# A change to a kernel

A Trainium2 kernel in Tile for eight cores. Each change is traced through the code before it is run; then its result is given, and at the end why.

## The inputs

From the reference program:

~~~python
kernel_name = 'mk_seq_preln_d1_jaxref_r4_cc7249'
~~~

The reference program's inputs, by name, type and shape, before any split over the cores:

~~~text
L0_attn_x: bfloat16 [16, 512, 256]
L0_attn_Wq: bfloat16 [256, 256]
L0_attn_bq: bfloat16 [256]
L0_attn_Wk: bfloat16 [256, 256]
L0_attn_bk: bfloat16 [256]
L0_attn_Wv: bfloat16 [256, 256]
L0_attn_bv: bfloat16 [256]
L0_attn_Wo: bfloat16 [256, 256]
L0_ffn_router_w: bfloat16 [8, 256]
L0_ffn_router_b: bfloat16 [8]
L0_ffn_temperature: bfloat16 [1]
L0_ffn_wg: bfloat16 [8, 256, 512]
L0_ffn_wp: bfloat16 [8, 256, 512]
L0_ffn_wo: bfloat16 [8, 512, 256]
~~~

## The kernel

This version passes the check below.

~~~python
from concourse import bass, mybir
from concourse.masks import make_identity
from concourse.libnrt import PhysicalAddress, get_dma_mask_from_physical, logical_to_physical_core_id
FP = mybir.dt.float32
BF = mybir.dt.bfloat16
U32 = mybir.dt.uint32
A = mybir.ActivationFunctionType
O = mybir.AluOpType
X = mybir.AxisListType.X
CAP = 192
def input_shard_spec():
    return {"L0_attn_x": (("core_a", "core_b", "hbm"), None, None)}
def kernel(tc, ins, outs):
    nc = tc.nc
    v, s, g_, pe = nc.vector, nc.scalar, nc.gpsimd, nc.tensor
    x = ins["L0_attn_x"]
    out = outs[0]
    ALL = [list(range(8))]
    with tc.sbuf_pool(name="const", bufs=1) as cp, tc.sbuf_pool(name="work", bufs=2) as wp_, \
            tc.psum_pool(name="pm", bufs=2) as pm:
        ES = {mybir.EngineType.PE, mybir.EngineType.Activation, mybir.EngineType.DVE}
        ordered = tc.manual_schedule(engines=ES | {mybir.EngineType.Pool})
        ordered.__enter__()
        early = tc.manual_schedule(engines={mybir.EngineType.SP})
        early.__enter__()
        xs = cp.tile([128, 8, 256], BF, name="xs")
        wn = {}
        for nm in ("k", "q"):
            wn[nm] = cp.tile([128, 2, 256], BF, name="wn" + nm)
        def ldx(eng, c0, n):
            b = c0 // 4
            eng.dma_start(out=xs[:, c0:c0 + n, :], in_=x[b].rearrange("(c p) e -> p c e", p=128)[:, c0 - 4 * b:c0 - 4 * b + n, :])
        def ldw(eng, t, nm):
            eng.dma_start(out=t[:], in_=ins[nm][:, :].rearrange("(c p) e -> p c e", p=128))
        ldx(nc.sync, 0, 2)
        ldx(s, 2, 2)
        ldw(nc.sync, wn["q"], "L0_attn_Wq")
        ldw(s, wn["k"], "L0_attn_Wk")
        wv_n = cp.tile([128, 2, 256], BF, name="wvn")
        bqk = cp.tile([4, 2, 4, 32], BF, name="bqk")
        bv = cp.tile([128, 256], BF, name="bv")
        ident = cp.tile([128, 128], BF, name="ident")
        make_identity(nc, ident[:])
        halfc = cp.tile([128, 4], FP, name="halfc")
        g_.memset(halfc[:], -0.5)
        v.memset(bqk[:], 0.0)
        for k, nm in enumerate(("q", "k")):
            nc.sync.dma_start(out=bqk[:, k, :, 0:16], in_=ins["L0_attn_b" + nm][:].rearrange("(g i d) -> g i d", g=4, i=4))
        ldw(nc.sync, wv_n, "L0_attn_Wv")
        warm = cp.tile([128, 4], FP, name="warm")
        s.activation(warm[:], halfc[:], A.Exp)
        nc.sync.dma_start(out=bv[:], in_=ins["L0_attn_bv"][:].partition_broadcast(128))
        ldx(nc.sync, 4, 4)
        wo_n = cp.tile([128, 2, 256], BF, name="won")
        nc.sync.dma_start(out=wo_n[:], in_=ins["L0_attn_Wo"][:, :].rearrange("(c p) e -> p c e", p=128))
        rb = cp.tile([128, 8], BF, name="rb")
        nc.sync.dma_start(out=rb[:], in_=ins["L0_ffn_router_b"][:].partition_broadcast(128))
        tmp = cp.tile([128, 1], BF, name="tmp")
        nc.sync.dma_start(out=tmp[:], in_=ins["L0_ffn_temperature"][:].partition_broadcast(128))
        rw_n = cp.tile([8, 256], BF, name="rwn")
        nc.sync.dma_start(out=rw_n[:], in_=ins["L0_ffn_router_w"][:, :])
        xrT = []
        for b in range(2):
            t = cp.tile([128, 2, 512], BF, name=f"xrT{b}")
            nc.sync.dma_start_transpose(out=t[:], in_=x[b])
            xrT.append(t)
        wg = cp.tile([128, 8, 2, 512], BF, name="wg")
        wpp = cp.tile([128, 8, 2, 512], BF, name="wpp")
        wo = cp.tile([128, 8, 4, 256], BF, name="wo")
        for e in range(8):
            nc.sync.dma_start(out=wg[:, e], in_=ins["L0_ffn_wg"][e].rearrange("(c p) f -> p c f", p=128))
            nc.sync.dma_start(out=wpp[:, e], in_=ins["L0_ffn_wp"][e].rearrange("(c p) f -> p c f", p=128))
            nc.sync.dma_start(out=wo[:, e], in_=ins["L0_ffn_wo"][e].rearrange("(c p) f -> p c f", p=128))
        ind = cp.tile([128, 4], FP, name="ind")
        sel4 = ident[:].rearrange("p (a b) -> p a b", a=4)
        augq = cp.tile([128, 512], BF, name="augq")
        augk = cp.tile([128, 512], BF, name="augk")
        v.memset(augq[:], 0.0)
        wT = {}
        for nm in ("k", "q"):
            wT[nm] = cp.tile([128, 2, 16, 32], BF, name="wT" + nm)
            v.memset(wT[nm][:, :, :, 16:32], 0.0)
        for r in (16, 17, 18):
            v.tensor_reduce(ind[:, r - 16:r - 15], sel4[:, :, r], X, O.add)
        v.tensor_scalar(augk[:], augq[:], ind[:, 2:3], None, O.add)
        v.tensor_copy(augq[:, 0:1], ind[:, 0:1])
        v.tensor_copy(augq[:, 511:512], ind[:, 1:2])
        v.tensor_scalar(augk[:, 511:512], ind[:, 0:1], -4.0e9, ind[:, 2:3], O.mult, O.add)
        v.tensor_scalar(augk[:, 0:1], ind[:, 1:2], -4.0e9, ind[:, 2:3], O.mult, O.add)
        aug = {"q": augq, "k": augk}
        bqkf = {nm: cp.tile([128, 4], FP, name=f"bf{nm}") for nm in ("q", "k")}
        identf = cp.tile([128, 128], FP, name="identf")
        ones = cp.tile([128, 128], FP, name="ones")
        onesb = cp.tile([128, 128], BF, name="onesb")
        io8i = cp.tile([128, 8], mybir.dt.int32, name="io8i")
        io8 = cp.tile([128, 8], FP, name="io8")
        base8 = cp.tile([128, 8], FP, name="base8")
        triu = cp.tile([128, 128], BF, name="triu")
        ioci = cp.tile([128, CAP], mybir.dt.int32, name="ioci")
        ioc = cp.tile([128, CAP], BF, name="ioc")
        def late_consts():
            for b in range(2):
                g_.memset(vA[b][:, :, :, 16:17], 1.0)
            g_.memset(onesb[:], 1.0)
            g_.tensor_copy(identf[:], ident[:])
            g_.memset(ones[:], 1.0)
            g_.iota(io8i[:], pattern=[[1, 8]], base=0, channel_multiplier=0)
            g_.tensor_copy(io8[:], io8i[:])
            g_.tensor_scalar(base8[:], io8[:], float(CAP), None, O.mult)
            g_.memset(triu[:], 1.0)
            g_.affine_select(out=triu[:], in_=triu[:], pattern=[[1, 128]], base=0, channel_multiplier=-1, compare_op=O.is_gt, fill=0.0)
            g_.iota(ioci[:], pattern=[[1, CAP]], base=0, channel_multiplier=0)
            g_.tensor_copy(ioc[:], ioci[:])
        invT = cp.tile([128, 1], FP, name="invT")
        sumrw = cp.tile([128, 8], FP, name="sumrw")
        rwT = cp.tile([128, 2, 8], BF, name="rwT")
        woT = cp.tile([128, 2, 272], BF, name="woT")
        wvT = cp.tile([128, 2, 256], BF, name="wvT")
        def mm(shape, dt=FP, nm="mm"):
            return pm.tile(list(shape), dt, name=nm, tag="mm")
        def prep_qk(nm, eng):
            pt = mm([128, 2, 256], BF)
            for c in range(2):
                for f in range(2):
                    pe.transpose(pt[:, c, 128 * f:128 * f + 128], wn[nm][:, f, 128 * c:128 * c + 128], ident[:])
            src = pt[:].rearrange("p c (h d) -> p c h d", h=16)
            (s.copy if eng is s else v.tensor_copy)(wT[nm][:, :, :, 0:16], src)
        def prep_v():
            pt = mm([128, 2, 256], BF)
            for c in range(2):
                for f in range(2):
                    pe.transpose(pt[:, c, 128 * f:128 * f + 128], wv_n[:, f, 128 * c:128 * c + 128], ident[:])
            v.tensor_copy(wvT[:], pt[:])
        def prep_o():
            pt = mm([128, 2, 256], BF)
            for c in range(2):
                for f in range(2):
                    pe.transpose(pt[:, c, 128 * f:128 * f + 128], wo_n[:, f, 128 * c:128 * c + 128], ident[:])
            v.tensor_copy(woT[:, :, 0:256], pt[:])
            ptr = mm([128, 2, 8], BF)
            for c in range(2):
                pe.transpose(ptr[:, c, :], rw_n[:, 128 * c:128 * c + 128], ident[0:8, 0:8])
            v.tensor_copy(rwT[:], ptr[:])
        def prep_r():
            pM = mm([128, 3, 8])
            for c in range(2):
                for f in range(2):
                    pe.matmul(pM[:, c, :], wo_n[:, f, 128 * c:128 * c + 128], rwT[:, f, :], start=f == 0, stop=f == 1)
            for f in range(2):
                pe.matmul(pM[:, 2, :], onesb[:], rwT[:, f, :], start=f == 0, stop=f == 1)
            mh = wp_.tile([128, 2, 8], FP, name="mh")
            v.tensor_copy(woT[:, :, 256:264], pM[:, 0:2, :])
            v.tensor_copy(mh[:], woT[:, :, 256:264])
            v.tensor_tensor(woT[:, :, 264:272], pM[:, 0:2, :], mh[:], O.subtract)
            v.tensor_copy(sumrw[:], pM[:, 2, :])
            v.tensor_scalar(invT[:], tmp[:], 0.1, None, O.max)
            v.reciprocal(invT[:], invT[:])
        def lnstats(src):
            st = wp_.tile([128, 4, 6], FP, name="st")
            mv = wp_.tile([128, 4, 2], FP, name="mv")
            rs = wp_.tile([128, 4], FP, name="rs")
            for c in range(4):
                v.bn_stats(st[:, c, :], src[:, c, :])
                v.bn_aggr(mv[:, c, :], st[:, c, :])
            g_.tensor_scalar(rs[:], mv[:, :, 1], 1e-5, None, O.add)
            g_.tensor_tensor(rs[:], rs[:], halfc[:], O.pow)
            return mv, rs
        def lnapply(src, dst, mv, rs, eng):
            for c in range(4):
                eng.tensor_scalar(dst[:, c, :], src[:, c, :], mv[:, c, 0:1], rs[:, c:c + 1], O.subtract, O.mult)
        def tr_tok(src, dst, copy):
            pt = mm([128, 2, 512], BF)
            for e in range(2):
                for c in range(4):
                    pe.transpose(pt[:, e, 128 * c:128 * c + 128], src[:, c, 128 * e:128 * e + 128], ident[:])
            copy(dst[:], pt[:])
        ap_cm = tc.sbuf_pool(name="att", bufs=1)
        ap_ = ap_cm.__enter__()
        qT, kT, vA, xT1 = [], [], [], []
        for b in range(2):
            qT.append(ap_.tile([128, 4, 512], BF, name=f"qt{b}"))
            kT.append(ap_.tile([128, 4, 512], BF, name=f"kt{b}"))
            va = ap_.tile([128, 4, 16, 17], BF, name=f"va{b}")
            vA.append(va)
            xT1.append(ap_.tile([128, 2, 512], BF, name=f"xT{b}"))
        def ln1(b, eng):
            xn = ap_.tile([128, 4, 256], BF, name="xn", bufs=1)
            src = xs[:, 4 * b:4 * b + 4]
            lnapply(src, xn, *lnstats(src), eng)
            return xn
        def qk(b, gi, nm, cuts=(0, 512)):
            dst = qT[b] if nm == "q" else kT[b]
            ps = mm([128, 512])
            for c in range(2):
                pe.matmul(ps[:], wT[nm][:, c, 4 * gi:4 * gi + 4, :].rearrange("p a b -> p (a b)"), xT1[b][:, c, :], start=c == 0, stop=c == 1)
            for lo, hi in zip(cuts, cuts[1:]):
                v.scalar_tensor_tensor(dst[:, gi, lo:hi], ps[:, lo:hi], bqkf[nm][:, gi:gi + 1], aug[nm][:, lo:hi], O.add, O.add)
        def vproj(b, t2):
            ps = mm([128, 2, 256])
            for t in range(2):
                for c in range(2):
                    pe.matmul(ps[:, t, :], xT1[b][:, c, 128 * (2 * t2 + t):128 * (2 * t2 + t) + 128], wvT[:, c, :], start=c == 0, stop=c == 1)
            v.tensor_tensor(vA[b][:, 2 * t2:2 * t2 + 2, :, 0:16], ps[:].rearrange("p t (h d) -> p t h d", h=16),
                            bv[:].rearrange("p (h d) -> p h d", h=16).unsqueeze(1).to_broadcast([128, 2, 16, 16]), O.add)
        mine = [cp.tile([128, 1024], BF, name=f"mine{b}") for b in range(2)]
        rcp = cp.tile([128, 2, 4, 2, 8], FP, name="rcp")
        attk = [cp.tile([128, 4, 256], BF, name=f"attk{b}") for b in range(2)]
        def scores(u, pr):
            b, gi, kc = u
            ps = psc.tile([128, 2, 512], FP, name="ps", tag="ps")
            for j in range(2):
                r = 32 * (2 * pr + j)
                pe.matmul(ps[:, j, :], kT[b][r:r + 32, gi, 128 * kc:128 * kc + 128], qT[b][r:r + 32, gi, :],
                          start=True, stop=True, tile_position=(r, 0))
            return ps
        def expo(ps):
            p = ap_.tile([128, 2, 512], BF, name="p", bufs=15)
            s.activation(p[:], ps[:], A.Exp, scale=0.25)
            return p
        po = [None]
        def pv(m, q, pts):
            b, gi, pr, j = m // 4, m % 4, q // 2, q % 2
            if not j:
                po[0] = mm([128, 4, 2, 17])
            o = po[0]
            for t in range(4):
                for k in range(4):
                    pe.matmul(o[:, t, j, :], pts[k][pr][:, j, 128 * t:128 * t + 128], vA[b][:, k, 4 * gi + 2 * pr + j, :],
                              start=k == 0, stop=k == 3)
            if j:
                rc = rcp[:, b, gi, pr, :].rearrange("p (t i) -> p t i", t=4)
                v.reciprocal(rc, o[:, :, :, 16])
                h = 4 * gi + 2 * pr
                v.tensor_tensor(attk[b][:, :, 16 * h:16 * h + 32].rearrange("p t (i d) -> p t i d", i=2), o[:, :, :, 0:16],
                                rc.unsqueeze(3).to_broadcast([128, 4, 2, 16]), O.mult)
        def wt(nm, shape=(128, 4, 8), dt=FP):
            return wp_.tile(list(shape), dt, name=nm)
        def b4(a):
            return a.unsqueeze(2).to_broadcast([128, 4, 8])
        def b8(a):
            return a.unsqueeze(1).to_broadcast([128, 4, 8])
        res = [None, None]
        state = [{}, {}]
        def after(b, tail):
            ev = s.copy if tail else v.tensor_copy
            st = state[b]
            def keep(key, make):
                if key not in st:
                    st[key] = make()
                return st[key]
            def s_att():
                st["aT"] = wp_.tile([128, 2, 512], BF, name="aT", bufs=1)
                tr_tok(attk[b], st["aT"], ev)
                keep("x1", lambda: wp_.tile([128, 4, 256], FP, name="x1"))
                keep("L", lambda: wt("L"))
                keep("st", lambda: wt("st", (128, 4, 6)))
                keep("mv", lambda: wt("mv", (128, 4, 2)))
                keep("rs", lambda: wt("rs", (128, 4)))
                keep("xn", lambda: wp_.tile([128, 4, 256], BF, name="xn2"))
            def s_wo(ts):
                def go():
                    for t in ts:
                        ps = (tm if tail else mm)([128, 272])
                        for c in range(2):
                            pe.matmul(ps[:], st["aT"][:, c, 128 * t:128 * t + 128], woT[:, c, :], start=c == 0, stop=False)
                        for c in range(2):
                            pe.matmul(ps[:, 256:264], xrT[b][:, c, 128 * t:128 * t + 128], rwT[:, c, :], start=False, stop=c == 1 and not tail)
                        if tail:
                            pe.matmul(ps[:, 0:256], ident[:], xs[:, 4 * b + t, :], start=False, stop=True)
                            s.copy(st["x1"][:, t, :], ps[:, 0:256])
                        else:
                            v.tensor_tensor(st["x1"][:, t, :], ps[:, 0:256], xs[:, 4 * b + t, :], O.add)
                        v.tensor_reduce(st["L"][:, t, :], ps[:, 256:272].rearrange("p (a e) -> p e a", a=2), X, O.add)
                        v.bn_stats(st["st"][:, t, :], ps[:, 0:256] if tail else st["x1"][:, t, :])
                        v.bn_aggr(st["mv"][:, t, :], st["st"][:, t, :])
                return go
            def s_ln():
                mv, rs, L = st["mv"], st["rs"], st["L"]
                g_.tensor_scalar(rs[:], mv[:, :, 1], 1e-5, None, O.add)
                g_.tensor_tensor(rs[:], rs[:], halfc[:], O.pow)
                t1 = wt("t1")
                v.tensor_tensor(t1[:], b4(mv[:, :, 0]), b8(sumrw[:]), O.mult)
                v.tensor_tensor(L[:], L[:], t1[:], O.subtract)
                v.tensor_tensor(L[:], L[:], b4(rs[:]), O.mult)
                v.tensor_tensor(L[:], L[:], b8(rb[:]), O.add)
                rm = wt("rm", (128, 4))
                v.tensor_reduce(rm[:], L[:], X, O.max)
                v.tensor_tensor(L[:], L[:], b4(rm[:]), O.subtract)
                lnapply(st["x1"], st["xn"], mv, rs, g_)
                g_.tensor_tensor(st["x1"][:], st["x1"][:], st["xn"][:], O.add)
            def s_c1():
                pt = mm([8, 4, 128])
                for t in range(4):
                    pe.transpose(pt[:, t, :], st["L"][:, t, :], identf[:])
                keep("cm", lambda: wt("cm", (8, 1)))
                v.tensor_reduce(st["cm"][:], pt[:].rearrange("p a b -> p (a b)"), X, O.max)
            def s_c2():
                pcm = mm([128, 8])
                pe.matmul(pcm[:], st["cm"][:].to_broadcast([8, 128]), identf[0:8, 0:8], start=True, stop=True)
                L = st["L"]
                v.tensor_tensor(L[:], L[:], b8(pcm[:]), O.subtract)
                keep("K", lambda: wt("K"))
                s.activation(st["K"][:], L[:], A.Exp, scale=invT[:])
                keep("r", lambda: wt("rsk", (128, 4)))
                keep("c", lambda: wt("csk", (128, 8)))
                keep("G", lambda: wt("G"))
                keep("R", lambda: wt("R", dt=BF))
                v.tensor_reduce(st["r"][:], st["K"][:], X, O.add)
                v.reciprocal(st["r"][:], st["r"][:])
                v.tensor_tensor(st["R"][:], st["K"][:], b4(st["r"][:]), O.mult)
            def s_it(it):
                def go():
                    K, r, c, G = st["K"], st["r"], st["c"], st["G"]
                    pc = mm([128, 8])
                    for t in range(4):
                        pe.matmul(pc[:], onesb[:], st["R"][:, t, :], start=t == 0, stop=t == 3)
                    v.reciprocal(c[:], pc[:])
                    v.tensor_tensor(G[:], K[:], b8(c[:]), O.mult)
                    if it < 2:
                        v.tensor_reduce(r[:], G[:], X, O.add)
                        v.reciprocal(r[:], r[:])
                        v.tensor_tensor(st["R"][:], K[:], b4(r[:]), O.mult)
                    else:
                        s_m()
                return go
            def s_m():
                r, G = st["r"], st["G"]
                v.tensor_tensor(G[:], G[:], b4(r[:]), O.mult)
                m8 = keep("m8", lambda: wt("m8"))
                ix = wt("ix", dt=U32)
                for t in range(4):
                    v.max(m8[:, t, :], G[:, t, :])
                for t in range(4):
                    v.max_index(ix[:, t, :], m8[:, t, :], G[:, t, :])
                ixf = wt("ixf", (128, 4, 2))
                v.tensor_copy(ixf[:], ix[:, :, 0:2])
                o1 = keep("o1", lambda: wt("o1"))
                m = keep("m", lambda: wt("m", dt=BF))
                v.tensor_tensor(o1[:], b8(io8[:]), b4(ixf[:, :, 0]), O.is_equal)
                v.tensor_tensor(m[:], b8(io8[:]), b4(ixf[:, :, 1]), O.is_equal)
                v.tensor_tensor(m[:], o1[:], m[:], O.add)
                keep("oh", lambda: [wp_.tile([128, 4, 2, CAP], BF, name=f"oh{k}") for k in range(4)])
            def s_top():
                G, m, m8 = st["G"], st["m"], st["m8"]
                pr = mm([128, 4, 8])
                pe.matmul(pr[:], triu[:], m[:], start=True, stop=False)
                for d in range(1, 4):
                    pe.matmul(pr[:, d:4, :], onesb[:], m[:, 0:4 - d, :], start=False, stop=d == 3)
                rk = keep("rk", lambda: wt("rk"))
                v.scalar_tensor_tensor(rk[:], pr[:], 1.0, m[:], O.add, O.mult)
                v.tensor_scalar(rk[:], rk[:], -1.0, None, O.add)
                s_oh(0)()
                q = wt("q", (128, 4))
                v.tensor_reduce(q[:], G[:], X, O.add)
                v.tensor_scalar(q[:], q[:], 1e-8, 1e-8, O.add, O.mult)
                v.tensor_tensor(q[:], q[:], m8[:, :, 0], O.add)
                v.tensor_tensor(q[:], q[:], m8[:, :, 1], O.add)
                v.reciprocal(q[:], q[:])
                gk = keep("gk", lambda: wt("gk", (128, 4, 2)))
                v.tensor_tensor(gk[:], m8[:, :, 0:2], q[:].unsqueeze(2).to_broadcast([128, 4, 2]), O.mult)
                gw = keep("gw", lambda: wt("gw", dt=BF))
                v.tensor_tensor(G[:], G[:], m[:], O.mult)
                v.tensor_tensor(gw[:], G[:], b4(q[:]), O.mult)
                keep("idx", lambda: wt("idx", (128, 2, 4), U32))
                keep("ov", lambda: wt("ov"))
                res[b] = (st["xn"], st["x1"], gw, st["oh"], st["idx"], gk)
            def s_rows():
                pos, p1, rk, m, ov = wt("pos"), wt("p1"), st["rk"], st["m"], st["ov"]
                v.tensor_scalar(ov[:], rk[:], float(CAP), None, O.is_ge)
                v.tensor_tensor(pos[:], rk[:], b8(base8[:]), O.add)
                v.scalar_tensor_tensor(pos[:], ov[:], 4096.0, pos[:], O.mult, O.add)
                v.tensor_scalar(pos[:], pos[:], 4.0 * CAP if b else 8.0 * CAP, None, O.min)
                v.tensor_tensor(p1[:], st["o1"][:], pos[:], O.mult)
                v.tensor_tensor(pos[:], m[:], pos[:], O.mult)
                rows = wt("rows", (128, 2, 4))
                v.tensor_reduce(rows[:, 0, :], p1[:], X, O.add)
                v.tensor_reduce(rows[:, 1, :], pos[:], X, O.add)
                v.tensor_tensor(rows[:, 1, :], rows[:, 1, :], rows[:, 0, :], O.subtract)
                v.tensor_copy(st["idx"][:], rows[:])
            def s_oh(k, v=v):
                def go():
                    for e in range(2):
                        for t in range(4):
                            v.tensor_scalar(st["oh"][k][:, t, e, :], ioc[:], st["rk"][:, t, 2 * k + e:2 * k + e + 1], None, O.is_equal)
                return go
            wos = [s_wo(range(4))]
            return [s_att] + wos + [s_ln, s_c1, s_c2] + [s_it(i) for i in range(3)] + [s_top] + ([s_oh(3, g_), s_oh(1), s_oh(2)] if tail else [s_oh(2, g_), s_oh(3, g_), s_oh(1)]) + [s_rows]
        tp_ = ptl = None
        def tm(shape, dt=FP):
            return ptl.tile(list(shape), dt, name="tm", tag="tm") if phase[0] else mm(shape, dt)
        phase = [0]
        def copy(dst, src):
            (s.copy if phase[0] else v.tensor_copy)(dst, src)
        yd = [nc.dram_tensor("yd0", [8 * CAP + 1, 256], BF), nc.dram_tensor("yd1", [4 * CAP + 1, 256], BF)]
        zrow = cp.tile([1, 256], BF, name="zrow")
        v.memset(zrow[:], 0.0)
        for b in range(2):
            nc.sync.dma_start(out=yd[b][(8 - 4 * b) * CAP:(8 - 4 * b) * CAP + 1, :], in_=zrow[:])
        class Sparse:
            def __init__(self, b):
                self.b = b
                self.xg, self.H, self.PO = {}, {}, {}
                self.xn, self.acc, self.gw, self.oh, self.idx, self.gk = res[b]
                self.ohf = [o[:].rearrange("p t e s -> p t (e s)") for o in self.oh]
            def gather(self, e):
                pgt = tm([128, 2, CAP])
                for d in range(2):
                    for t in range(4):
                        pe.matmul(pgt[:, d, :], self.xn[:, t, 128 * d:128 * d + 128], self.oh[e // 2][:, t, e % 2, :], start=t == 0, stop=t == 3)
                xg = cp.tile([128, 2, CAP], BF, name="xg", bufs=6)
                self.xg[e] = xg
                return lambda: copy(xg[:], pgt[:])
            def gates(self):
                self.gs = tp_.tile([128, 12, 2], FP, name="gs")
                self.ohT = tp_.tile([128, 12, 512], BF, name="ohT")
                gsp = mm([128, 12, 2])
                for T in range(6, 12):
                    k = T // 3
                    for t in range(4):
                        pe.matmul(gsp[:, T, :], self.ohf[k][:, t, 128 * (T % 3):128 * (T % 3) + 128], self.gw[:, t, 2 * k:2 * k + 2], start=t == 0, stop=t == 3)
                return lambda: v.tensor_copy(self.gs[:, 6:12, :], gsp[:, 6:12, :])
            def gp(self, e, f2):
                if not f2:
                    self.H[e] = cp.tile([128, 4, CAP], BF, name="h", bufs=4)
                if not phase[0]:
                    for f in (2 * f2, 2 * f2 + 1):
                        ps = mm([128, 2, CAP])
                        for k, w in enumerate((wg, wpp)):
                            for c in range(2):
                                pe.matmul(ps[:, k, :], w[:, e, c, 128 * f:128 * f + 128], self.xg[e][:, c, :], start=c == 0, stop=c == 1)
                        rg = cp.tile([128, 2, CAP], BF, name="rg", bufs=3)
                        v.tensor_scalar(rg[:, 0, :], ps[:, 0, :], 0.0, None, O.max)
                        v.tensor_tensor(self.H[e][:, f, :], ps[:, 1, :], rg[:, 0, :], O.mult)
                    return None
                pg = tm([128, 2, CAP])
                pp = tm([128, 2, CAP])
                for w, dst in ((wg, pg), (wpp, pp)):
                    for f in range(2):
                        for c in range(2):
                            pe.matmul(dst[:, f, :], w[:, e, c, 128 * (2 * f2 + f):128 * (2 * f2 + f) + 128], self.xg[e][:, c, :], start=c == 0, stop=c == 1)
                def ev():
                    rg = cp.tile([128, 2, CAP], BF, name="rg", bufs=3)
                    s.activation(rg[:], pg[:], A.Relu)
                    v.tensor_tensor(self.H[e][:, 2 * f2:2 * f2 + 2, :], pp[:], rg[:], O.mult)
                return ev
            def trans(self, ep, half):
                tiles = (3 * ep + 1, 3 * ep + 2) if half else (3 * ep,)
                pT = mm([128, len(tiles), 512], BF)
                for k, T in enumerate(tiles):
                    for t in range(4):
                        pe.transpose(pT[:, k, 128 * t:128 * t + 128], self.ohf[ep][:, t, 128 * (T % 3):128 * (T % 3) + 128], ident[:])
                return lambda: v.tensor_copy(self.ohT[:, tiles[0]:tiles[-1] + 1, :], pT[:])
            def yy(self, ep):
                if not ep:
                    self.Y = (tp_ if self.b else cp).tile([128, 12, 256], BF, name=f"Y{self.b}")
                y0, y1, y2 = tm([128, 256]), tm([128, 256]), tm([128, 256])
                H0, H1 = self.H[2 * ep], self.H[2 * ep + 1]
                for f in range(4):
                    pe.matmul(y0[:], H0[:, f, 0:128], wo[:, 2 * ep, f, :], start=f == 0, stop=f == 3)
                for f in range(4):
                    pe.matmul(y1[0:64, :], H0[:, f, 128:192], wo[:, 2 * ep, f, :], start=f == 0, stop=f == 3, tile_position=(0, 0))
                    pe.matmul(y1[64:128, :], H1[:, f, 0:64], wo[:, 2 * ep + 1, f, :], start=f == 0, stop=f == 3, tile_position=(0, 64))
                for f in range(4):
                    pe.matmul(y2[:], H1[:, f, 64:192], wo[:, 2 * ep + 1, f, :], start=f == 0, stop=f == 3)
                def ev():
                    T, Y = 3 * ep, self.Y
                    if not self.b or ep < 2:
                        for k, y in enumerate((y0, y1, y2)):
                            s.copy(Y[:, T + k, :], y[:])
                        nc.sync.dma_start(out=yd[self.b][128 * T:128 * T + 384, :].rearrange("(k p) d -> p k d", p=128), in_=Y[:, T:T + 3, :])
                        return
                    gs = self.gs
                    s.mul(Y[:, T, :], y0[:], gs[:, T, 0:1])
                    s.mul(Y[0:64, T + 1, :], y1[0:64, :], gs[0:64, T + 1, 0:1])
                    s.mul(Y[64:128, T + 1, :], y1[64:128, :], gs[64:128, T + 1, 1:2])
                    s.mul(Y[:, T + 2, :], y2[:], gs[:, T + 2, 1:2])
                return ev
            def out(self, t):
                return mine[self.b][:, 256 * t:256 * t + 256]
            def comb(self, t, last):
                if not last:
                    self.PO[t] = tm([128, 256])
                po = self.PO[t]
                for T in range(9, 12) if last else range(6, 9):
                    pe.matmul(po[:], self.ohT[:, T, 128 * t:128 * t + 128], self.Y[:, T, :], start=T == 6, stop=T == 11)
                if not last:
                    return None
                return lambda: v.tensor_tensor(self.out(t), po[:], self.acc[:, t, :], O.add)
            def fetch(self):
                self.yg = tp_.tile([128, 2, 4, 256], BF, name="yg", bufs=2)
                for t in range(4):
                    for k in range(2):
                        g_.indirect_dma_start(out=self.yg[:, k, t, :], out_offset=None, in_=yd[self.b][:, :],
                                              in_offset=bass.IndirectOffsetOnAxis(ap=self.idx[:, k, t:t + 1], axis=0))
            def mix(self, t):
                acc, gk = self.acc[:, t, :], self.gk
                v.scalar_tensor_tensor(acc, self.yg[:, 0, t, :], gk[:, t, 0:1], acc, O.mult, O.add)
                v.scalar_tensor_tensor(acc if self.b else self.out(t), self.yg[:, 1, t, :], gk[:, t, 1:2], acc, O.mult, O.add)
        def run(seq):
            ev = None
            for f in seq:
                nev = f()
                if ev:
                    ev()
                ev = nev
                yield
            if ev:
                ev()
        def pieces_a(S):
            seq = [lambda: S.gather(0), lambda: S.gather(1)]
            for ep in range(4):
                for e in (2 * ep, 2 * ep + 1):
                    seq += [lambda e=e: S.gp(e, 0), lambda e=e: S.gp(e, 1)]
                    if e + 2 < 8:
                        seq.append(lambda e=e: S.gather(e + 2))
                    if e == 2 * ep and ep:
                        seq.append(lambda ep=ep: S.yy(ep - 1))
            return run(seq + [lambda: None, lambda: S.yy(3)])
        def pieces_b(S, Sa):
            seq = [lambda: S.gather(0), lambda: S.gather(1)]
            for ep in range(4):
                for e in (2 * ep, 2 * ep + 1):
                    seq += [lambda e=e: S.gp(e, 0), lambda e=e: S.gp(e, 1)]
                    if e == 2 * ep and ep:
                        seq.append(lambda ep=ep: S.yy(ep - 1))
                    if e == 5:
                        seq.append(S.fetch)
                    if e + 2 < 8:
                        seq.append(lambda e=e: S.gather(e + 2))
                    if e in (4, 5):
                        seq += [lambda e=e: Sa.mix(2 * e - 8), lambda e=e: Sa.mix(2 * e - 7)]
                    if e == 3:
                        seq.append(S.gates)
                    if ep > 1:
                        seq.append(lambda ep=ep, e=e: S.trans(ep, e % 2))
            seq.append(lambda: S.yy(3))
            for t in range(4):
                seq += [lambda t=t: S.comb(t, 0), lambda t=t: S.mix(t), lambda t=t: S.comb(t, 1)]
            return run(seq)
        I32 = mybir.dt.int32
        flags = cp.tile([1, 4], I32, name="flags")
        def s_flags():
            fl = wt("fl", (128, 4))
            r2 = rcp[:].rearrange("p a b c d -> p (a b c d)")
            v.tensor_reduce(fl[:, 0:1], r2, X, O.max)
            v.tensor_reduce(fl[:, 3:4], r2, X, O.min)
            v.tensor_scalar(fl[:, 0:1], fl[:, 0:1], 1e30, None, O.is_gt)
            v.tensor_scalar(fl[:, 3:4], fl[:, 3:4], 1e-30, None, O.is_lt)
            v.tensor_tensor(fl[:, 0:1], fl[:, 0:1], fl[:, 3:4], O.add)
            for b in range(2):
                v.tensor_reduce(fl[:, 1 + b:2 + b], state[b]["ov"][:].rearrange("p a b -> p (a b)"), X, O.max)
            v.tensor_reduce(fl[:, 3:4], fl[:, 0:3], X, O.add)
            ps = mm([1, 4])
            pe.matmul(ps[:], ones[:, 0:1], fl[:], start=True, stop=True)
            v.tensor_copy(flags[:], ps[:])
        ALLE = [mybir.EngineType.PE, mybir.EngineType.Activation, mybir.EngineType.DVE, mybir.EngineType.Pool]
        def flag(ap, engines=ALLE):
            return nc.values_load(ap, engines=engines, min_val=0, max_val=1 << 16)
        def dense(b, e, fb, xT, gov):
            h = fb.tile([128, 4, 512], BF, name="fh")
            for f in range(4):
                pg, pp = tm([128, 512]), tm([128, 512])
                for w, dst in ((wg, pg), (wpp, pp)):
                    for c in range(2):
                        pe.matmul(dst[:], w[:, e, c, 128 * f:128 * f + 128], xT[:, c, :], start=c == 0, stop=c == 1)
                r = fb.tile([128, 512], BF, name="fr")
                s.activation(r[:], pg[:], A.Relu)
                v.tensor_tensor(h[:, f, :], pp[:], r[:], O.mult)
            acc = res[b][1]
            for t in range(4):
                y = tm([128, 256])
                for f in range(4):
                    pe.matmul(y[:], h[:, f, 128 * t:128 * t + 128], wo[:, e, f, :], start=f == 0, stop=f == 3)
                v.scalar_tensor_tensor(acc[:, t, :], y[:], gov[:, t, e:e + 1], acc[:, t, :], O.mult, O.add)
        def mend_overflow(b, fb):
            st = state[b]
            xT = fb.tile([128, 2, 512], BF, name="fxT")
            tr_tok(st["xn"], xT, v.tensor_copy)
            gov = fb.tile([128, 4, 8], FP, name="fgov")
            v.tensor_tensor(gov[:], st["gw"][:], st["ov"][:], O.mult)
            cnt = fb.tile([1, 8], I32, name="fcnt")
            ps = mm([1, 8])
            for t in range(4):
                pe.matmul(ps[:], ones[:, 0:1], st["ov"][:, t, :], start=t == 0, stop=t == 3)
            v.tensor_copy(cnt[:], ps[:])
            for e in range(8):
                with tc.If(flag(cnt[0:1, e:e + 1]) > 0):
                    dense(b, e, fb, xT, gov)
        def check_and_mend():
            with tc.If(flag(flags[0:1, 3:4]) > 0):
                with tc.sbuf_pool(name="fb", bufs=1) as fb:
                    for b in range(2):
                        with tc.If(flag(flags[0:1, 1 + b:2 + b]) > 0):
                            mend_overflow(b, fb)
        def prelude():
            xn = ap_.tile([128, 4, 256], BF, name="xn", bufs=1)
            st = wp_.tile([128, 4, 6], FP, name="st0")
            mv = wp_.tile([128, 4, 2], FP, name="mv0")
            rs = wp_.tile([128, 4], FP, name="rs0")
            nb = wp_.tile([128, 4], FP, name="nb0")
            for hf in range(2):
                for c in (2 * hf, 2 * hf + 1):
                    v.bn_stats(st[:, c, :], xs[:, c, :])
                for c in (2 * hf, 2 * hf + 1):
                    v.bn_aggr(mv[:, c, :], st[:, c, :])
                h2 = slice(2 * hf, 2 * hf + 2)
                g_.tensor_scalar(rs[:, h2], mv[:, h2, 1], 1e-5, None, O.add)
                g_.tensor_tensor(rs[:, h2], rs[:, h2], halfc[:, 0:2], O.pow)
            late_consts()
            prep_qk("q", s)
            prep_qk("k", s)
            pb = mm([128, 2, 4], BF)
            for k in range(2):
                pe.transpose(pb[:, k, :], bqk[:, k].rearrange("g i d -> g (i d)"), ident[0:4, 0:4])
            pt = mm([128, 2, 512], BF)
            for hf in range(2):
                h2 = slice(2 * hf, 2 * hf + 2)
                c = 2 * hf
                v.scalar_tensor_tensor(nb[:, h2], mv[:, h2, 0], -1.0, rs[:, h2], O.mult, O.mult)
                v.tensor_scalar(xn[:, c, :], xs[:, c, :], mv[:, c, 0:1], rs[:, c:c + 1], O.subtract, O.mult)
                c += 1
                s.activation(xn[:, c, :], xs[:, c, :], A.Identity, bias=nb[:, c:c + 1], scale=rs[:, c:c + 1])
                for c in (2 * hf, 2 * hf + 1):
                    for e in range(2):
                        pe.transpose(pt[:, e, 128 * c:128 * c + 128], xn[:, c, 128 * e:128 * e + 128], ident[:])
                if not hf:
                    for k, nm in enumerate(("q", "k")):
                        v.tensor_copy(bqkf[nm][:], pb[:, k, :])
            v.tensor_copy(xT1[0][:, 0, :], pt[:, 0, :])
            s.copy(xT1[0][:, 1, :], pt[:, 1, :])
            prep_v()
            qk(0, 0, "q")
            qk(0, 0, "k", (0, 128, 512))
        prelude()
        early.__exit__(None, None, None)
        units = [(b, gi, kc) for b in range(2) for gi in range(4) for kc in range(4)]
        bg = {}
        def at(n, f):
            bg.setdefault(n, []).append(f)
        xnb = []
        jobs = [lambda: qk(0, 1, "q"), lambda: qk(0, 1, "k"), lambda: vproj(0, 0), lambda: vproj(0, 1),
                lambda: qk(0, 2, "q"), lambda: qk(0, 2, "k"), lambda: tr_tok(xnb[0], xT1[1], v.tensor_copy),
                lambda: qk(0, 3, "q"), lambda: qk(0, 3, "k"), prep_o, prep_r, lambda: vproj(1, 0), lambda: vproj(1, 1)]
        for gi in range(4):
            jobs += [lambda gi=gi: qk(1, gi, "q"), lambda gi=gi: qk(1, gi, "k")]
        slot = [0, 1, 2, 3, 4, 5, 6, 7, 8, 9, 9, 10, 10, 11, 12, 13, 14, 15, 16, 17, 18]
        for n, f in zip(slot, jobs):
            at(n, f)
        at(1, lambda: xnb.append(ln1(1, g_)))
        SA = []
        for n, f in zip((18, 19, 20, 22, 23, 24, 25, 26, 27, 27, 27, 28, 29), after(0, False)):
            at(n, f)
        pa = []
        def start_a():
            SA.append(Sparse(0))
            pa.append(pieces_a(SA[0]))
        at(27, start_a)
        for n in range(30, 32):
            at(n, lambda: next(pa[0]))
        psc_cm = tc.psum_pool(name="psc", bufs=3)
        psc = psc_cm.__enter__()
        pend = [scores(units[0], 0), scores(units[0], 1)]
        pts = {}
        for n, u in enumerate(units):
            ps = [expo(pend[0]), expo(pend[1])]
            pts.setdefault(n // 4, []).append(ps)
            if n + 1 < len(units):
                pend = [scores(units[n + 1], 0), scores(units[n + 1], 1)]
            if n >= 4:
                m, q = n // 4 - 1, n % 4
                for q in ((2 * q, 2 * q + 1) if q < 2 else ()) if m == 3 else (q,):
                    pv(m, q, pts[m])
            for f in bg.get(n, []):
                f()
        for q in range(4):
            pv(7, q, pts[7])
        phase[0] = 1
        psc_cm.__exit__(None, None, None)
        ap_cm.__exit__(None, None, None)
        pt_cm = tc.psum_pool(name="ptl", bufs=6, reuse_waits="tile")
        ptl = pt_cm.__enter__()
        def send_all():
            with tc.collective(replica_groups=ALL, shared_outs=[e[:] for e in every], sems=8) as cc:
                for arm in tc.SwitchCoreId([mybir.EngineType.Pool, mybir.EngineType.SP], n=256):
                    first = arm.logical - arm.logical % 8
                    phys = [logical_to_physical_core_id(first + r, arm.node_id_4, trn_type="TRN2") for r in range(8)]
                    masks = [get_dma_mask_from_physical(p, phys[0]) for p in phys]
                    me = arm.logical % 8
                    to = PhysicalAddress.from_phys(phys[0])
                    for k in range(8):
                        cc.remote_dma(every[k][:, me, :], mine[k // 4][:, 256 * (k % 4):256 * (k % 4) + 256], remote_sem=cc.sems[k],
                                      pid=to.pnc, routing_id=to.rid, dma_engine_mask=masks[me])
                    if me == 0:
                        for k in range(8):
                            cc.wait_inc(cc.sems[k], sum(bin(m).count("1") for m in masks), acquire=[every[k][:]])
                        for k in range(8):
                            nc.sync.dma_start(out=out.rearrange("(r b) (t p) d -> b t p r d", b=2, p=128)[k // 4, k % 4], in_=every[k][:])
        gen = pa[0]
        next(gen)
        for f, k in zip(after(1, True) + [s_flags], (2, 1, 5, 1, 2, 2, 2, 3, 1, 1, 1, 1, 1, 1)):
            f()
            for _ in range(k):
                next(gen, None)
        for _ in gen:
            pass
        check_and_mend()
        tp_cm = tc.sbuf_pool(name="tail", bufs=1, reuse_waits="tile")
        tp_ = tp_cm.__enter__()
        every = [tp_.tile([128, 8, 256], BF, name=f"every{k}") for k in range(8)]
        SA[0].fetch()
        for _ in pieces_b(Sparse(1), SA[0]):
            pass
        ordered.__exit__(None, None, None)
        send_all()
        pt_cm.__exit__(None, None, None)
        tp_cm.__exit__(None, None, None)
~~~

## The check

Each version is built for the chip and then run in the instruction-level simulator with its race detector on. The run must end, and the outputs must be finite and agree with the reference within bounds. A version can fail by a data race, a semaphore race, a deadlock, NaN or inf, wrong values, a read of memory that it has not written, or a refusal by the build. The simulator fills memory that was never written with NaN and refuses most reads of bytes that still belong to an earlier tile. Tile gives a tile its slot at its first write; tiles of one tag take their slots in the order in which the code first writes them, while other ready work may be reordered; a deadlock over slots is found when the kernel is built. The race detector takes semaphore waits and drains, with what follows from them, as order. Queue order serves between TensorE's matmuls and transposes, except in the row-tile case below; on another engine it does not order a compute instruction's write after an earlier compute instruction's read, whatever the distance. It also counts as data races, when nothing orders them, two engines on one PSUM bank and 32-partition quadrant, reads included; two matmuls from different row tiles of one tiling mode into one bank and quadrant; and two Pool instructions in which different Q7 cores both read or both write the same 16 partitions, the cores being counted from each operand's start partition. A wait on an engine's compute instruction covers its earlier compute instructions. Most reads of SBUF or PSUM bytes last written under another tensor's name are refused, padding included.

## Change 1, to the kernel above

~~~diff
--- before.py
+++ after.py
@@ -156,9 +156,9 @@
             v.tensor_scalar(invT[:], tmp[:], 0.1, None, O.max)
             v.reciprocal(invT[:], invT[:])
         def lnstats(src):
-            st = wp_.tile([128, 4, 6], FP, name="st")
-            mv = wp_.tile([128, 4, 2], FP, name="mv")
-            rs = wp_.tile([128, 4], FP, name="rs")
+            st = wp_.tile([128, 4, 6], FP, name="st1")
+            mv = wp_.tile([128, 4, 2], FP, name="mv1")
+            rs = wp_.tile([128, 4], FP, name="rs1")
             for c in range(4):
                 v.bn_stats(st[:, c, :], src[:, c, :])
                 v.bn_aggr(mv[:, c, :], st[:, c, :])
@@ -188,19 +188,21 @@
             src = xs[:, 4 * b:4 * b + 4]
             lnapply(src, xn, *lnstats(src), eng)
             return xn
-        def qk(b, gi, nm, cuts=(0, 512)):
-            dst = qT[b] if nm == "q" else kT[b]
+        def qk(b, gi, nm, cuts=(0, 512), dst=None, xT=None):
+            dst = (qT[b] if nm == "q" else kT[b])[:, gi, :] if dst is None else dst[:]
+            xT = xT or xT1[b]
             ps = mm([128, 512])
             for c in range(2):
-                pe.matmul(ps[:], wT[nm][:, c, 4 * gi:4 * gi + 4, :].rearrange("p a b -> p (a b)"), xT1[b][:, c, :], start=c == 0, stop=c == 1)
+                pe.matmul(ps[:], wT[nm][:, c, 4 * gi:4 * gi + 4, :].rearrange("p a b -> p (a b)"), xT[:, c, :], start=c == 0, stop=c == 1)
             for lo, hi in zip(cuts, cuts[1:]):
-                v.scalar_tensor_tensor(dst[:, gi, lo:hi], ps[:, lo:hi], bqkf[nm][:, gi:gi + 1], aug[nm][:, lo:hi], O.add, O.add)
-        def vproj(b, t2):
+                v.scalar_tensor_tensor(dst[:, lo:hi], ps[:, lo:hi], bqkf[nm][:, gi:gi + 1], aug[nm][:, lo:hi], O.add, O.add)
+        def vproj(b, t2, dst=None, xT=None):
+            dst, xT = dst or vA[b], xT or xT1[b]
             ps = mm([128, 2, 256])
             for t in range(2):
                 for c in range(2):
-                    pe.matmul(ps[:, t, :], xT1[b][:, c, 128 * (2 * t2 + t):128 * (2 * t2 + t) + 128], wvT[:, c, :], start=c == 0, stop=c == 1)
-            v.tensor_tensor(vA[b][:, 2 * t2:2 * t2 + 2, :, 0:16], ps[:].rearrange("p t (h d) -> p t h d", h=16),
+                    pe.matmul(ps[:, t, :], xT[:, c, 128 * (2 * t2 + t):128 * (2 * t2 + t) + 128], wvT[:, c, :], start=c == 0, stop=c == 1)
+            v.tensor_tensor(dst[:, 2 * t2:2 * t2 + 2, :, 0:16], ps[:].rearrange("p t (h d) -> p t h d", h=16),
                             bv[:].rearrange("p (h d) -> p h d", h=16).unsqueeze(1).to_broadcast([128, 2, 16, 16]), O.add)
         mine = [cp.tile([128, 1024], BF, name=f"mine{b}") for b in range(2)]
         rcp = cp.tile([128, 2, 4, 2, 8], FP, name="rcp")
@@ -241,6 +243,7 @@
             return a.unsqueeze(1).to_broadcast([128, 4, 8])
         res = [None, None]
         state = [{}, {}]
+        fl = cp.tile([128, 4], FP, name="fl")
         def after(b, tail):
             ev = s.copy if tail else v.tensor_copy
             st = state[b]
@@ -341,7 +344,7 @@
                 v.tensor_tensor(m[:], o1[:], m[:], O.add)
                 keep("oh", lambda: [wp_.tile([128, 4, 2, CAP], BF, name=f"oh{k}") for k in range(4)])
             def s_top():
-                G, m, m8 = st["G"], st["m"], st["m8"]
+                m = st["m"]
                 pr = mm([128, 4, 8])
                 pe.matmul(pr[:], triu[:], m[:], start=True, stop=False)
                 for d in range(1, 4):
@@ -349,7 +352,11 @@
                 rk = keep("rk", lambda: wt("rk"))
                 v.scalar_tensor_tensor(rk[:], pr[:], 1.0, m[:], O.add, O.mult)
                 v.tensor_scalar(rk[:], rk[:], -1.0, None, O.add)
-                s_oh(0)()
+                v.tensor_reduce(fl[:, 1 + b:2 + b], rk[:].rearrange("p a b -> p (a b)"), X, O.max)
+                if b:
+                    v.tensor_scalar(fl[:, 1:3], fl[:, 1:3], float(CAP), None, O.is_ge)
+            def s_gates():
+                G, m, m8 = st["G"], st["m"], st["m8"]
                 q = wt("q", (128, 4))
                 v.tensor_reduce(q[:], G[:], X, O.add)
                 v.tensor_scalar(q[:], q[:], 1e-8, 1e-8, O.add, O.mult)
@@ -384,7 +391,8 @@
                             v.tensor_scalar(st["oh"][k][:, t, e, :], ioc[:], st["rk"][:, t, 2 * k + e:2 * k + e + 1], None, O.is_equal)
                 return go
             wos = [s_wo(range(4))]
-            return [s_att] + wos + [s_ln, s_c1, s_c2] + [s_it(i) for i in range(3)] + [s_top] + ([s_oh(3, g_), s_oh(1), s_oh(2)] if tail else [s_oh(2, g_), s_oh(3, g_), s_oh(1)]) + [s_rows]
+            return [s_att] + wos + [s_ln, s_c1, s_c2] + [s_it(i) for i in range(3)] + [s_top] + ([s_oh(0), s_gates, s_oh(3, g_), s_oh(1), s_oh(2)] if tail else
+                    [s_oh(0), s_gates, s_oh(2, g_), s_oh(3, g_), s_oh(1)]) + [s_rows]
         tp_ = ptl = None
         def tm(shape, dt=FP):
             return ptl.tile(list(shape), dt, name="tm", tag="tm") if phase[0] else mm(shape, dt)
@@ -539,23 +547,23 @@
             return run(seq)
         I32 = mybir.dt.int32
         flags = cp.tile([1, 4], I32, name="flags")
-        def s_flags():
-            fl = wt("fl", (128, 4))
+        def s_range():
             r2 = rcp[:].rearrange("p a b c d -> p (a b c d)")
             v.tensor_reduce(fl[:, 0:1], r2, X, O.max)
             v.tensor_reduce(fl[:, 3:4], r2, X, O.min)
             v.tensor_scalar(fl[:, 0:1], fl[:, 0:1], 1e30, None, O.is_gt)
             v.tensor_scalar(fl[:, 3:4], fl[:, 3:4], 1e-30, None, O.is_lt)
             v.tensor_tensor(fl[:, 0:1], fl[:, 0:1], fl[:, 3:4], O.add)
-            for b in range(2):
-                v.tensor_reduce(fl[:, 1 + b:2 + b], state[b]["ov"][:].rearrange("p a b -> p (a b)"), X, O.max)
-            v.tensor_reduce(fl[:, 3:4], fl[:, 0:3], X, O.add)
-            ps = mm([1, 4])
-            pe.matmul(ps[:], ones[:, 0:1], fl[:], start=True, stop=True)
-            v.tensor_copy(flags[:], ps[:])
-        ALLE = [mybir.EngineType.PE, mybir.EngineType.Activation, mybir.EngineType.DVE, mybir.EngineType.Pool]
+            v.memset(fl[:, 3:4], 0.0)
+        def s_flags():
+            ps = mm([1, 8])
+            pe.matmul(ps[:, 0:4], ones[:, 0:1], fl[:], start=True, stop=True)
+            v.tensor_copy(flags[:], ps[:, 0:4])
+            v.tensor_tensor(flags[:, 3:4], flags[:, 0:1], flags[:, 1:2], O.max)
+            v.tensor_tensor(flags[:, 3:4], flags[:, 3:4], flags[:, 2:3], O.max)
+        ALLE = [mybir.EngineType.PE, mybir.EngineType.Activation, mybir.EngineType.DVE, mybir.EngineType.Pool, mybir.EngineType.SP]
         def flag(ap, engines=ALLE):
-            return nc.values_load(ap, engines=engines, min_val=0, max_val=1 << 16)
+            return nc.values_load(ap, engines=engines)
         def dense(b, e, fb, xT, gov):
             h = fb.tile([128, 4, 512], BF, name="fh")
             for f in range(4):
@@ -574,11 +582,11 @@
                 v.scalar_tensor_tensor(acc[:, t, :], y[:], gov[:, t, e:e + 1], acc[:, t, :], O.mult, O.add)
         def mend_overflow(b, fb):
             st = state[b]
-            xT = fb.tile([128, 2, 512], BF, name="fxT")
+            xT = fb.tile([128, 2, 512], BF, name=f"fxT{b}")
             tr_tok(st["xn"], xT, v.tensor_copy)
-            gov = fb.tile([128, 4, 8], FP, name="fgov")
+            gov = fb.tile([128, 4, 8], FP, name=f"fgov{b}")
             v.tensor_tensor(gov[:], st["gw"][:], st["ov"][:], O.mult)
-            cnt = fb.tile([1, 8], I32, name="fcnt")
+            cnt = fb.tile([1, 8], I32, name=f"fcnt{b}")
             ps = mm([1, 8])
             for t in range(4):
                 pe.matmul(ps[:], ones[:, 0:1], st["ov"][:, t, :], start=t == 0, stop=t == 3)
@@ -586,9 +594,49 @@
             for e in range(8):
                 with tc.If(flag(cnt[0:1, e:e + 1]) > 0):
                     dense(b, e, fb, xT, gov)
+        def mend_softmax(fb):
+            q1, k1 = fb.tile([128, 512], BF, name="fq"), fb.tile([128, 512], BF, name="fk")
+            va, xT = fb.tile([128, 4, 16, 17], BF, name="fva"), fb.tile([128, 2, 512], BF, name="fxT")
+            p, pT = fb.tile([128, 512], BF, name="fp"), fb.tile([128, 4, 128], BF, name="fpT")
+            mx, rc, xn = fb.tile([128, 1], FP, name="fmx"), fb.tile([128, 1], FP, name="frc"), fb.tile([128, 4, 256], BF, name="fxn")
+            v.memset(va[:, :, :, 16:17], 1.0)
+            for b in range(2):
+                src = xs[:, 4 * b:4 * b + 4]
+                lnapply(src, xn, *lnstats(src), v)
+                tr_tok(xn, xT, v.tensor_copy)
+                for t2 in range(2):
+                    vproj(b, t2, va, xT)
+                for gi in range(4):
+                    qk(b, gi, "q", dst=q1, xT=xT)
+                    qk(b, gi, "k", dst=k1, xT=xT)
+                    for i in range(4):
+                        h, r = 4 * gi + i, 32 * i
+                        for t in range(4):
+                            sc = tm([128, 512])
+                            pe.matmul(sc[:], q1[r:r + 32, 128 * t:128 * t + 128], k1[r:r + 32, :], start=True, stop=True, tile_position=(r, 0))
+                            v.tensor_reduce(mx[:], sc[:], X, O.max)
+                            v.tensor_scalar(mx[:], mx[:], -0.25, None, O.mult)
+                            s.activation(p[:], sc[:], A.Exp, scale=0.25, bias=mx[:])
+                            pt = mm([128, 4, 128], BF)
+                            for k in range(4):
+                                pe.transpose(pt[:, k, :], p[:, 128 * k:128 * k + 128], ident[:])
+                            v.tensor_copy(pT[:], pt[:])
+                            o = mm([128, 17])
+                            for k in range(4):
+                                pe.matmul(o[:], pT[:, k, :], va[:, k, h, :], start=k == 0, stop=k == 3)
+                            v.reciprocal(rc[:], o[:, 16:17])
+                            v.tensor_scalar(attk[b][:, t, 16 * h:16 * h + 16], o[:, 0:16], rc[:], None, O.mult)
+            for b in range(2):
+                for f in after(b, True):
+                    f()
+            for _ in pieces_a(SA[0]):
+                pass
+            s_flags()
         def check_and_mend():
             with tc.If(flag(flags[0:1, 3:4]) > 0):
                 with tc.sbuf_pool(name="fb", bufs=1) as fb:
+                    with tc.If(flag(flags[0:1, 0:1]) > 0):
+                        mend_softmax(fb)
                     for b in range(2):
                         with tc.If(flag(flags[0:1, 1 + b:2 + b]) > 0):
                             mend_overflow(b, fb)
@@ -648,7 +696,7 @@
             at(n, f)
         at(1, lambda: xnb.append(ln1(1, g_)))
         SA = []
-        for n, f in zip((18, 19, 20, 22, 23, 24, 25, 26, 27, 27, 27, 28, 29), after(0, False)):
+        for n, f in zip((18, 19, 20, 22, 23, 24, 25, 26, 27, 27, 27, 27, 27, 28, 29), after(0, False)):
             at(n, f)
         pa = []
         def start_a():
@@ -697,7 +745,10 @@
                             nc.sync.dma_start(out=out.rearrange("(r b) (t p) d -> b t p r d", b=2, p=128)[k // 4, k % 4], in_=every[k][:])
         gen = pa[0]
         next(gen)
-        for f, k in zip(after(1, True) + [s_flags], (2, 1, 5, 1, 2, 2, 2, 3, 1, 1, 1, 1, 1, 1)):
+        chain = after(1, True)
+        chain.insert(3, s_range)
+        chain.insert(11, s_flags)
+        for f, k in zip(chain, (2, 1, 0, 5, 1, 2, 2, 2, 3, 2, 1, 0, 1, 0, 1, 1, 1)):
             f()
             for _ in range(k):
                 next(gen, None)
~~~

### Trace

1. The hunks, in order.
 - `lnstats`: tags `st`, `mv`, `rs` become `st1`, `mv1`, `rs1` in `wp_`.
 - `qk` and `vproj`: optional `dst` and `xT`; the default target is `qT[b][:, gi, :]`, `kT[b][:, gi, :]` or `vA[b]`.
 - `fl`: a [128,4] FP tile in `cp`, replacing the `wp_` one.
 - `s_top`: writes `fl[:, 1+b]`, loses `s_oh(0)()`; the gate arithmetic moves to `s_gates`.
 - Stage list: 15 entries in place of 13.
 - `s_flags`: split into `s_range` and `s_flags`; `ps` is [1,8]; two int32 max steps on `flags`.
 - `ALLE` gains SP; `values_load` loses its bounds.
 - `mend_overflow`: tags get a `b` suffix.
 - `mend_softmax`: new, inside a new `If`.
 - Background slots: 15 numbers. Tail chain: two inserts and 17 counts.

2. Tag renames. `wp_` has two buffers, and state 0 and state 1 each keep a `st`, `mv` and `rs`. With `mend_softmax` reading the kept ones again, both slots stay held until then. Would a further `lnstats` tile wait for ever? It now asks for `st1`, `mv1`, `rs1`, which only `ln1(1, g_)` and the two mend calls use, each finished before a third is needed. No slot cycle arises here.

3. `qk` and `vproj`. In the normal path `qk(0, 0, "k", (0, 128, 512))` makes `dst = kT[0][:, 0, :]`, a [128,512] view, and writes `dst[:, 0:128]`, then `dst[:, 128:512]`: the same bytes as before. The last call, `qk(1, 3, "k")`, writes `kT[1][:, 3, 0:512]`. `vproj(1, 1)` takes `vA[1]` and `xT1[1]`. `xT or xT1[b]` tests a tile object for truth; whether that class defines truth is not printed. For None the default is chosen.

4. Stage list, first batch. `after(0, False)` is att, wo, ln, c1, c2, it0, it1, it2, top, oh0, gates, oh2, oh3, oh1, rows: 15. The slots are 18, 19, 20, 22, 23, 24, 25, 26, 27 five times, 28, 29: also 15, so `zip` drops nothing. `start_a` is appended to 27 after these, so `Sparse(0)` reads `res[0]` after `s_gates` has set it. `oh[1]` is written at 28 and rows at 29, before `next(pa[0])` at 30.

5. Tail chain. `after(1, True)` has 15 entries. `insert(3, s_range)` lands after `s_ln`: att 0, wo 1, ln 2, range 3, c1 4, c2 5, it 6 to 8, top 9, oh0 10. `insert(11, s_flags)` lands next, then gates, oh3, oh1, oh2, rows. That is 17, and the tuple 2,1,0,5,1,2,2,2,3,2,1,0,1,0,1,1,1 has 17. `s_rows` runs, so `ov` exists for `mend_overflow`. `Sparse(1)` is built later, when `res[1]` is set.

6. Is every column of `fl` written before the matmul reads [128,4]? Column 1: `v.tensor_reduce(fl[:, 1 + b:2 + b], rk...)` at n = 27 with b = 0. Column 2: the same with b = 1 at position 9. Columns 0 and 3: `s_range` at position 3, ending in `v.memset(fl[:, 3:4], 0.0)`. `rcp` has been filled, since `pv(7, q, ...)` for q = 0 to 3 comes before. Every column has a writer under the name `fl`, and the tile stays in `cp`.

7. Meaning of the flags. Column 1 holds the raw maximum rank until b = 1, when `fl[:, 1:3]` is compared with 192 once for both columns. Some `rk >= 192` holds exactly when the maximum is at least 192, so it matches the old reduction over `ov`. The matmul sums 128 ones and zeros. `flags[:, 3:4]` becomes the maximum of columns 0, 1 and 2, non-zero exactly when one is. Values are at most 256, exact in the fp32 arithmetic that the Trainium skill's VectorE page gives. In-place DVE steps on `flags` and `fl` need a wait or an explicit drain on that engine, since the skill says the DRAIN after every DVE op does not make a same-engine read after write safe; these are ordinary tile accesses that Tile tracks.

8. PSUM for `s_flags`. `ps` is [1,8], columns 0:4 are written and `ps[:, 0:4]` is read, so no unwritten word is touched. It is one `mm` tile of two banks, freed by the copy. The pieces interleaved there use `tm`, phase being 1; the largest pending set is `yy` with three plus `gp` with two, 5 of 6.

9. SP in `ALLE`. `mend_softmax` runs `pieces_a`, whose `yy` issues `nc.sync.dma_start`, so SP must take the branch too; the list now includes it. `early` left its manual schedule after `prelude`. `values_load` without bounds feeds only `> 0`, never an address. Its default handling is not printed.

10. Branch body, built even when not taken. Does any stage rerun ask for a third live slot? `after(b, True)` passes through `keep` for x1, L, st, mv, rs, xn, cm, K, r, c, G, R, m8, o1, m, oh, rk, gk, gw, idx and ov, so no new tiles appear. New ones (aT, t1, rm, ix, ixf, q, pos, p1, rows) are short-lived under their own tags. `pieces_a(SA[0])` makes a second `Y0` in a one-slot tag; the first is last read by its DMAs to `yd0`, issued before. `xg`, `h` and `rg` rotate as in the first pass. No slot cycle is found.

11. Can a tile made only inside the branch be read after it when it is skipped? `SA[0].Y`, `SA[0].H`, `SA[0].xg` and `st["aT"]` are replaced while tracing. Afterwards `SA[0].fetch` and `mix` read `yd[0]`, `idx`, `acc` and `gk`, and `Sparse(1)` reads `res[1]`, all kept tiles. `pieces_b(Sparse(1), SA[0])` uses SA only for `mix`. Nothing outside reads a branch-only tile.

12. Operand legality in `mend_softmax`. PSUM is read only by `v` and `s`; `bias=mx[:]` and `rc[:]` are [128,1] FP. Bf16 transposes write bf16 PSUM tiles. `q1[r:r+32, ...]` and `k1[r:r+32, :]` start at 0, 32, 64 and 96, matching `tile_position=(r, 0)`. A [128,512] FP output fills one bank.

13. Space, worth a sum. `cp` comes to about 103,072 bytes per partition, `wp_` to 43,840 and `att` to 57,600: 204,512 in all. The tail pool needs 59,488, for 206,400. The SBUF page gives about 208 KiB, 212,992 bytes. `fb` needs about 20 KiB, while neither `att` nor the tail is open. It fits.

14. Weighing. Two things rest on unprinted behaviour: truth of a tile object and `values_load` without bounds. Neither shows a fault. If the inputs raise no range flag, `mend_softmax` is skipped and the normal path computes the same values. The riskiest new access is the matmul's read of `fl[:]`, gathered from three stages; it closes with `v.memset(fl[:, 3:4], 0.0)` and `chain.insert(11, s_flags)`, after `s_top`. The forecast is a pass.

Verdict before the run: it passes the check (chance of passing: 77 in 100).

### Result

The version passed the check.

## Why change 1 passed

A near version deadlocked:

~~~text
concourse.bass_interp.DeadlockException: Deadlock detected!
Tile st_2170 (needed by I-2173, InstBNStats from kernel.py::163) is waiting for a slot of tag 'st' (without tag= or offset=, a tile's tag is its name) of pool 'work' (bufs=2); all of that tag's slots are held by st_1573, st_928.
If the tiles on a line above must be live at the same time, raise bufs= for their tag or give some of them another tag.
Core 0, ins I-2174, InstBNStatsAggregate from kernel.py::164 deadlocked waiting for instruction I-2173, InstBNStats from kernel.py::163 to complete in instruction I-2174
[cut]
~~~

From that version to this one:

~~~diff
--- before.py
+++ after.py
@@ -157,7 +157,7 @@
             v.reciprocal(invT[:], invT[:])
         def lnstats(src):
-            st = wp_.tile([128, 4, 6], FP, name="st")
-            mv = wp_.tile([128, 4, 2], FP, name="mv")
-            rs = wp_.tile([128, 4], FP, name="rs")
+            st = wp_.tile([128, 4, 6], FP, name="st1")
+            mv = wp_.tile([128, 4, 2], FP, name="mv1")
+            rs = wp_.tile([128, 4], FP, name="rs1")
             for c in range(4):
                 v.bn_stats(st[:, c, :], src[:, c, :])
@@ -562,5 +562,5 @@
             v.tensor_tensor(flags[:, 3:4], flags[:, 0:1], flags[:, 1:2], O.max)
             v.tensor_tensor(flags[:, 3:4], flags[:, 3:4], flags[:, 2:3], O.max)
-        ALLE = [mybir.EngineType.PE, mybir.EngineType.Activation, mybir.EngineType.DVE, mybir.EngineType.Pool]
+        ALLE = [mybir.EngineType.PE, mybir.EngineType.Activation, mybir.EngineType.DVE, mybir.EngineType.Pool, mybir.EngineType.SP]
         def flag(ap, engines=ALLE):
             return nc.values_load(ap, engines=engines)
~~~

The riskiest point is `mend_softmax`, whose instructions are built even though they sit under an `If`. It calls `lnstats` twice and then reruns `after(b, True)`, where `keep` hands back the `st`, `mv` and `rs` tiles that each `state[b]` already holds. Pool `work` has `bufs=2`, so those two kept tiles fill both slots of each tag at least up to the rerun's last use.

The near version still named the `lnstats` tile `st`. Its message says `st_2170`, needed by an `InstBNStats`, waits for a slot of tag 'st' while `st_1573` and `st_928` hold both. Those two are likely the tiles kept in `state[0]` and `state[1]`. The new tile is written before the rerun that still uses them, so the wait cannot end. `mv` and `rs` are kept the same way; the part of the message shown names only `st`.

The line `st = wp_.tile([128, 4, 6], FP, name="st1")`, with `mv1` and `rs1`, gives `lnstats` its own slots: its three calls use each tile briefly and nothing keeps it. The message states the rule: without `tag=` or `offset=`, a tile's tag is its name, and its slots are `bufs`.

The base kernel used `st` in `lnstats` safely, because its only call there, `ln1(1, g_)` at unit 1, comes before any tile is kept.

On a chip. No chip run of this version is shown, and a pass in the simulator leaves that open.

The trace in hindsight. The forecast was right, and step 2 decided it: it named the kept tiles, the two slots and the renaming that frees `lnstats` from them. Step 10 closed the same risk for the rerun of `after`.

Step 8 is false in "`ps` is [1,8] ... one `mm` tile of two banks": eight fp32 values are 32 bytes, within one 2 KiB bank; two is the number of `mm` buffers. Step 7 is inexact in "The matmul sums 128 ones and zeros": column 0 of `fl` adds two comparisons and can hold 2, which the step's bound of 256 does allow for.

Steps 3 and 9 rested on unprinted behaviour, the truth of a tile object and `values_load` without bounds. The pass settles that both build. It does not show `mend_softmax` giving right values, since whether the branch was taken is not printed. The near version also left SP out of `ALLE`; the part of its message shown says nothing about that.

To carry over. When a change adds a branch that reruns code using kept tiles, list for each tag of the pool the tiles still live there, and check that any helper called in the branch does not ask for a slot of the same name beyond `bufs`.
